# A change to a kernel

A Trainium2 kernel in raw Bass. Each change is traced through the code before it is run; then its result is given, and at the end why.

## The inputs

From the reference program:

~~~python
kernel_name = 'mk_decoder_preln_d4_seqx_r8_ba68d5'
~~~

The reference program's inputs, by name, type and shape:

~~~text
x: float32 [16, 256, 128]
ctx_1024: float32 [16, 64, 128]
mask_BxS2_bf0: bool [16, 64]
L0_attn_w_in: float32 [384, 128]
L0_attn_b_in: float32 [384]
L0_attn_w_out: float32 [128, 128]
L0_attn_b_out: float32 [128]
L0_xattn_Wq: float32 [16, 128, 8]
L0_xattn_bq: float32 [16, 8]
L0_xattn_Wk: float32 [16, 128, 8]
L0_xattn_bk: float32 [16, 8]
L0_xattn_Wv: float32 [16, 128, 8]
L0_xattn_bv: float32 [16, 8]
L0_xattn_Wo: float32 [128, 128]
L0_xattn_bo: float32 [128]
L0_ffn_gate_w: float32 [16, 128]
L0_ffn_Wg: float32 [16, 256, 128]
L0_ffn_Wu: float32 [16, 256, 128]
L0_ffn_Wd: float32 [16, 128, 256]
L0_ffn_Ws_g: float32 [256, 128]
L0_ffn_Ws_u: float32 [256, 128]
L0_ffn_Ws_d: float32 [128, 256]
L1_attn_Wq: float32 [128, 32]
L1_attn_Wk: float32 [128, 32]
L1_attn_Wvdown: float32 [128, 32]
L1_attn_Wvup: float32 [32, 128]
L1_xattn_Wq: float32 [128, 128]
L1_xattn_bq: float32 [128]
L1_xattn_Wkv: float32 [128, 256]
L1_xattn_bkv: float32 [256]
L1_xattn_Wout: float32 [128, 128]
L1_xattn_bout: float32 [128]
L1_ffn_w1: float32 [512, 128]
L1_ffn_b1: float32 [512]
L1_ffn_w2: float32 [128, 512]
L1_ffn_b2: float32 [128]
L2_attn_w_in: float32 [384, 128]
L2_attn_b_in: float32 [384]
L2_attn_w_out: float32 [128, 128]
L2_attn_b_out: float32 [128]
L2_xattn_ln_g: float32 [128]
L2_xattn_ln_b: float32 [128]
L2_xattn_cln_g: float32 [128]
L2_xattn_cln_b: float32 [128]
L2_xattn_Wq: float32 [128, 1024]
L2_xattn_Wkv: float32 [128, 128]
L2_xattn_Wo: float32 [1024, 128]
L2_xattn_Wff1: float32 [128, 1024]
L2_xattn_Wff2: float32 [512, 128]
L2_ffn_W1: float32 [8, 128, 512]
L2_ffn_b1: float32 [8, 512]
L2_ffn_W2: float32 [8, 512, 128]
L2_ffn_b2: float32 [8, 128]
L2_ffn_Wr: float32 [128, 8]
L2_ffn_br: float32 [8]
L3_attn_Wq: float32 [128, 128]
L3_attn_Wk: float32 [128, 128]
L3_attn_Wv: float32 [128, 128]
L3_attn_Wo: float32 [128, 128]
L3_attn_bo: float32 [128]
L3_xattn_Wq: float32 [128, 128]
L3_xattn_bq: float32 [128]
L3_xattn_Wk: float32 [128, 128]
L3_xattn_bk: float32 [128]
L3_xattn_Wv: float32 [128, 128]
L3_xattn_bv: float32 [128]
L3_xattn_Wp: float32 [128, 128]
L3_xattn_bp: float32 [128]
L3_xattn_scale: float32 [1]
L3_ffn_W: float32 [128, 128]
L3_ffn_Wp: float32 [32, 128]
L3_ffn_bp: float32 [32]
L3_ffn_sim: float32 [32, 4]
L3_ffn_temp: float32 [1]
L3_ffn_Wd0: float32 [1, 128]
L3_ffn_Wu0: float32 [128, 1]
L3_ffn_Wd1: float32 [2, 128]
L3_ffn_Wu1: float32 [128, 2]
L3_ffn_Wd2: float32 [4, 128]
L3_ffn_Wu2: float32 [128, 4]
L3_ffn_Wd3: float32 [8, 128]
L3_ffn_Wu3: float32 [128, 8]
~~~

## The kernel

This version passes the check below. Parts that the changes do not touch are left out, as marked.

~~~python
from contextlib import ExitStack
import concourse.bass as bass
from concourse import mybir
F32 = mybir.dt.float32
F16 = mybir.dt.float16
BF16 = mybir.dt.bfloat16
U8 = mybir.dt.uint8
ACT = mybir.ActivationFunctionType
ALU = mybir.AluOpType
X = mybir.AxisListType.X
P = 128
BATCH, SEQ, D = 16, 256, 128
# ... lines 13 to 15 left out
TILES = SEQ // P
BANK = 512
HEADS, HD = 16, 8
QUADS, SLOTS = 4, 4
EXPERTS, CAP, EXP_F = 16, 32, 256
MOE, MOE_H, MOE_C = 8, 512, 4
# ... lines 22 to 28 left out
MHA = {
    "L0a": dict(nq=64, nk=64, ctx=False),
    "L0x": dict(nq=SEQ, nk=KEYS, ctx=True),
    "L1x": dict(nq=SEQ, nk=KEYS, ctx=True),
    "L2a": dict(nq=SEQ, nk=SEQ, ctx=False),
    "L3a": dict(nq=SEQ, nk=SEQ, ctx=False),
    "L3x": dict(nq=SEQ, nk=KEYS, ctx=True),
}
MHA_ORDER = list(MHA)
BIASED = ("L0a", "L0x", "L1x", "L2a", "L3x")
LAYERS = ["L0a", "L0x", "L0f", "L1a", "L1x", "L1f", "L2a", "L2x", "L2f", "L3a", "L3x", "L3f"]
GROUPS = {
    "base": [("ident", 128), ("lo_q", 1), ("lo_k", 1), ("slot", 1), ("part", 3), ("mask_qk", 64), ("mask_kq", 64),
             ("count", 32), ("spread", 512)],
    **{k: [("wq", 128), ("wk", 128), ("wv", 128), ("wo", 128), ("scale", 1)] for k in MHA},
# ... lines 44 to 58 left out
LOAD_ORDER = ["base", "L3x", "L3f", "L2a", "L0a", "L0x", "L0f", "L1a", "L1x", "L2x", "L2f", "L3a"]
def weight_columns():
    at, where, spans = 0, {}, {}
# ... lines 62 to 69 left out
    where, at = {}, 0
# ... lines 71 to 79 left out
        self.sem, self.value, self.reached = sem, {}, 0
# ... lines 81 to 85 left out
    def at(self, *key):
        return self.value[key]
    def hit(self, *key):
        self.reached += 1
        assert self.value[key] == self.reached, (key, self.value[key], self.reached)
        return 1
# ... lines 92 to 95 left out
def norm_vector(nc, dve, link, S, L):
    for t in range(TILES):
        ins = nc.vector.bn_stats(S.stats[:, t], S.x[:, t])
    link(ins)
    for t in range(TILES):
        ins = nc.vector.bn_aggr(S.mv[:, t], S.stats[:, t])
    link(ins)
    nc.vector.tensor_scalar(S.var[:], S.mv[:, 0:TILES, 1], EPS, None, ALU.add).then_inc(S.V.sem, S.V.hit(L, "var"))
    yield
    dve.wait_ge(S.G.sem, S.G.at(L, "rstd"))
    for t in range(TILES):
        ins = nc.vector.tensor_scalar(S.xn[:, t], S.x[:, t], S.mv[:, t, 0:1], S.rstd[:, t:t + 1],
                                      ALU.subtract, ALU.mult)
# ... lines 109 to 122 left out
        ins = nc.tensor.transpose(S.bank(2)[:, t * P:(t + 1) * P], S.xn[:, t], K.ident)
# ... lines 124 to 133 left out
def first_units(c):
    tiles = max(1, c["nq"] // P)
    blocks = [(t, g) for t in range(tiles) for g in range(QUADS)]
    per = min(BANK // c["nk"], len(blocks))
    return [(j, blocks[a:a + per]) for a in range(0, len(blocks), per) for j in range(SLOTS)]
def second_units(c):
    if c["nk"] == 64:
        return [(j, list(range(QUADS)), 0) for j in range(SLOTS)]
# ... lines 142 to 149 stand in the diff
    sets = u2 // max(1, c["nk"] // P)
# ... lines 151 to 157 stand in the diff
        + second_order(c, lambda u: ("s2", u), lambda n: ("pv", n)) + ["oT", "y"],
        gpsimd=["wide"])
def second_order(c, score, value):
    units, tiles = len(second_units(c)), max(1, c["nk"] // P)
    out = []
    for n in range(units // tiles):
        out += [score(n * tiles + k) for k in range(tiles)]
        if n:
            out.append(value(n - 1))
    return out + [value(units // tiles - 1)]
def project(nc, pe, K, S, L, before):
    c = MHA[L]
    T, V, A, W = S.T, S.V, S.A, K.w
    nq, nk, ps = c["nq"], c["nk"], S.ps
    kt = max(1, nk // P)
# ... lines 173 to 178 left out
    for name, w, part, act_in, n in (("q", wq, 0, S.xnT, nq), ("k", wk, 32, src, nk)):
        biased = L in BIASED or name == "k"
        for g in range(QUADS):
            out = ps[:, (0 if name == "q" else 2) * BANK + g * n:][:, 0:n]
            ins = nc.tensor.matmul(out, w[:, g * P:(g + 1) * P], act_in[:, 0:n], start=True, stop=not biased)
            if biased:
                ins = nc.tensor.matmul(out, rows[part:part + 3, g * P:(g + 1) * P], K.ones_bf[part:part + 3, 0:n],
# ... lines 186 to 190 left out
    pe.wait_ge(V.sem, V.at(L, "kop"))
    if nk == 64:
        for half in range(2):
            out = S.misc[64 * half:64 * half + 64, 0:64].rearrange("p (i c) -> p i c", i=2)
            cols = lambda a: a.rearrange("p (i b c) -> p b i c", i=2, b=2)[:, half]
            ins = nc.tensor.matmul(out, src[:, 0:64], cols(W(L, "wv")), start=True, stop=L not in BIASED)
            if L in BIASED:
                ins = nc.tensor.matmul(out, K.ones_bf[64:67, 0:64], cols(rows[64:67, 0:P]), start=False, stop=True)
    for k in range(kt) if nk > 64 else ():
        out = S.misc[:, k * P:(k + 1) * P]
        ins = nc.tensor.matmul(out, src[:, k * P:(k + 1) * P], W(L, "wv"), start=True, stop=L not in BIASED)
        if L in BIASED:
            ins = nc.tensor.matmul(out, K.ones_bf[64:67, 0:P], rows[64:67, 0:P], start=False, stop=True)
    ins.then_inc(T.sem, T.hit(L, "v"))
def output(nc, pe, K, S, L):
    c = MHA[L]
    T, V, A = S.T, S.V, S.A
    qt, mq, rows = max(1, c["nq"] // P), min(c["nq"], P), K.rows[L]
    yield
    yield
    pe.wait_ge(V.sem, V.at(L, "on"))
    for t in range(qt):
        ins = nc.tensor.transpose(S.bank(0)[:, t * P:t * P + mq], S.on[0:mq, t], K.ident[0:mq, 0:mq])
# ... lines 214 to 217 left out
    for t in range(qt):
        out = S.bank(1)[0:mq, t * P:(t + 1) * P]
        nc.tensor.matmul(out, S.oT[:, t * P:t * P + mq], K.w(L, "wo"), start=True, stop=False)
        ins = nc.tensor.matmul(out, K.ones_bf[64:67, 0:mq], rows[64:67, P:2 * P], start=False, stop=True)
# ... lines 222 to 224 left out
def high_parts(nc, act, S, L):
    c = MHA[L]
    T, V, A = S.T, S.V, S.A
    nq, nk = c["nq"], c["nk"]
    yield
    act.wait_ge(T.sem, T.at(L, "q"))
    nc.scalar.activation(S.hi[:, 0:4 * nq], S.ps[:, 0:4 * nq], ACT.Copy).then_inc(A.sem, A.hit(L, "qh"))
    act.wait_ge(T.sem, T.at(L, "k"))
    nc.scalar.activation(S.hi_k[:, 0:4 * nk], S.ps[:, 2 * BANK:2 * BANK + 4 * nk], ACT.Copy)\
# ... lines 234 to 236 left out
def operands(nc, dve, K, S, L):
    c = MHA[L]
    nq, nk = c["nq"], c["nk"]
    V, A = S.V, S.A
# ... lines 241 to 243 left out
    nc.vector.scalar_tensor_tensor(S.qop[:, 0:4 * nq], S.hi[:, 0:4 * nq], K.w("base", "lo_q"),
                                   S.ps[:, 0:4 * nq], ALU.mult, ALU.add).then_inc(V.sem, V.hit(L, "qop"))
    dve.wait_ge(A.sem, A.at(L, "kh"))
    nc.vector.scalar_tensor_tensor(S.kop[:, 0:4 * nk], S.hi_k[:, 0:4 * nk], K.w("base", "lo_k"),
                                   S.ps[:, 2 * BANK:2 * BANK + 4 * nk], ALU.mult, ALU.add)\
        .then_inc(V.sem, V.hit(L, "kop"))
    yield
def output_turned(nc, act, S, L):
    nq = MHA[L]["nq"]
# ... lines 253 to 256 left out
    nc.scalar.activation(S.oT[:, 0:nq], S.bank(0)[:, 0:nq], ACT.Copy).then_inc(S.A.sem, S.A.hit(L, "oTc"))
# ... lines 258 to 260 left out
def mha_tensor(nc, pe, K, S, L, before):
    c = MHA[L]
    T, V, A, W = S.T, S.V, S.A, K.w
    nq, nk, ps = c["nq"], c["nk"], S.ps
    qt, kt, mq, mk = max(1, nq // P), max(1, nk // P), min(nq, P), min(nk, P)
    src = S.ctxT if c["ctx"] else S.xnT
    yield from project(nc, pe, K, S, L, before)
    for u, (j, blocks) in enumerate(first_units(c)):
        bank, r = S.bank(u % 3), slice(32 * j, 32 * j + 32)
        if u >= 3:
            pe.wait_ge(V.sem, V.at(L, "max", u - 3))
        for n, (t, g) in enumerate(blocks):
            out = bank[0:mq, n * nk:(n + 1) * nk]
            ins = nc.tensor.matmul(out, S.qop[r, g * nq + t * P:][:, 0:mq], S.kop[r, g * nk:(g + 1) * nk],
                                   start=True, stop=L != "L1x")
            if L == "L1x":
                ins = nc.tensor.matmul(out, K.ones_bf[r.start:r.start + 1, 0:mq], S.mask_row[r.start:r.start + 1, :],
                                       start=False, stop=True)
        ins.then_inc(T.sem, T.hit(L, "s1", u))
        if u % 2 == 1:
            yield
    yield
    pe.wait_ge(V.sem, V.at(L, "negm"))
    for t in range(qt):
        for g in range(QUADS):
            ins = nc.tensor.transpose(S.misc_h[:, g * nq + t * P:][:, 0:mq], S.nm[0:mq, t, g], K.ident_h[0:mq, 0:mq])
# ... lines 287 to 293 stand in the diff
        if u < banks:
            pe.wait_ge(V.sem, V.at(L, "qmax"))
        elif L == "L0a":
            pe.wait_ge(V.sem, V.at(L, "masked", u - banks))
        else:
            pe.wait_ge(A.sem, A.at(L, "e", u - banks))
        for n, g in enumerate(groups):
            if nk == 64:
                out = bank[64 * (g % 2):64 * (g % 2) + 64, g // 2 * nq:(g // 2 + 1) * nq]
            else:
                out = bank[:, n * nq:(n + 1) * nq]
            ins = nc.tensor.matmul(out, S.kop[r, g * nk + k * P:][:, 0:mk], S.qop[r, g * nq:(g + 1) * nq],
                                   start=True, stop=True)
# ... lines 307 to 330 stand in the diff
            score(n * kt + k)
        if n:
            value(n - 1)
# ... lines 334 to 345 stand in the diff
        yield
    yield
    yield
    yield
    units = second_units(c)
    for u, (j, groups, k) in enumerate(units):
        cols = 2 * nq
        if L == "L0a":
            act.wait_ge(V.sem, V.at(L, "masked", u))
            scores = S.masked[:, u % 2, 0:cols]
        else:
            act.wait_ge(T.sem, T.at(L, "s2", u))
            scores = S.bank(u % banks)[:, 0:cols]
# ... lines 359 to 371 stand in the diff
def mha_vector(nc, dve, link, K, S, L, before):
    c = MHA[L]
    T, V, A = S.T, S.V, S.A
    nq, nk = c["nq"], c["nk"]
    qt, kt, mq, mk = max(1, nq // P), max(1, nk // P), min(nq, P), min(nk, P)
    yield from operands(nc, dve, K, S, L)
    dve.wait_ge(T.sem, T.at(L, "v"))
# ... lines 379 to 386 stand in the diff
        link(nc.vector.tensor_copy(parts[:, :, 0:HD], values))
        ins = nc.vector.tensor_tensor(parts[:, :, 9:9 + HD], values, parts[:, :, 0:HD], ALU.subtract)
    ins.then_inc(V.sem, V.hit(L, "vaug"))
    for u, (j, blocks) in enumerate(first_units(c)):
        dve.wait_ge(T.sem, T.at(L, "s1", u))
        n = len(blocks)
        scores = S.bank(u % 3)[0:mq, 0:n * nk].rearrange("p (n k) -> p n k", k=nk)
        if L == "L0a":
            if u >= 2:
                dve.wait_ge(V.sem, V.at(L, "max", u - 2))
            mask = K.w("base", "mask_qk")[0:mq].unsqueeze(1).to_broadcast([mq, n, nk])
            summed = S.masked[0:mq, u % 2, 0:n * nk].rearrange("p (n k) -> p n k", k=nk)
            nc.vector.tensor_tensor(summed, scores, mask, ALU.add).then_inc(V.sem, V.hit(L, "sum", u))
            dve.wait_ge(V.sem, V.at(L, "sum", u))
            scores = summed
        t0, g0 = blocks[0]
        if n <= QUADS:
            out = S.negm[0:mq, t0, g0:g0 + n, j]
        else:
            out = S.negm[0:mq, :, :, j]
            scores = scores.rearrange("p (t g) k -> p t g k", g=QUADS)
        nc.vector.tensor_reduce(out, scores, X, ALU.max, negate=True).then_inc(V.sem, V.hit(L, "max", u))
# ... lines 409 to 411 left out
    negm = S.negm[0:mq, 0:qt].rearrange("p t g j -> p (t g j)")
    high, rest = (S.nm[0:mq, 0:qt].rearrange("p t g (j s) -> p (t g j) s", s=32)[:, :, n] for n in (24, 25))
    link(nc.vector.tensor_scalar(high, negm, 1.0 / GUARD, None, ALU.mult))
    nc.vector.scalar_tensor_tensor(rest, negm, 1.0 / GUARD, high, ALU.mult, ALU.subtract)\
        .then_inc(V.sem, V.hit(L, "negm"))
    yield
    yield
    dve.wait_ge(T.sem, T.at(L, "mT"))
    nc.vector.tensor_tensor(S.qop[:, 0:4 * nq], S.misc_h[:, 0:4 * nq], S.qop[:, 0:4 * nq], ALU.add)\
        .then_inc(V.sem, V.hit(L, "qmax"))
    yield
    for u, (j, groups, k) in enumerate(second_units(c)):
        if L == "L0a":
            dve.wait_ge(T.sem, T.at(L, "s2", u))
            if u >= 2:
                dve.wait_ge(A.sem, A.at(L, "e", u - 2))
            mask = K.w("base", "mask_kq").unsqueeze(1).to_broadcast([P, 2, nq])
# ... lines 429 to 456 stand in the diff
    nc.vector.tensor_tensor(S.x[0:mq, 0:qt], S.bank(1)[0:mq, 0:qt * P].rearrange("p (t d) -> p t d", d=P),
                            S.x[0:mq, 0:qt], ALU.add).then_inc(V.sem, V.hit(L, "x"))
    yield
def l2a_plan():
    n = len(first_units(MHA["L2a"]))
    return dict(vector=["qop", "kop"] + [("max", u) for u in range(n)] + ["on", "x"],
                scalar=["qh", "kh"] + [("e", u) for u in range(n)] + ["oTc"],
                tensor=["q", "k", "v"] + [("s1", u) for u in range(n)] + ["oT", "y"], gpsimd=["wide"])
def l2a_tensor(nc, pe, K, S, L, before):
    T, V, A = S.T, S.V, S.A
    yield from project(nc, pe, K, S, L, before)
    for u, (j, blocks) in enumerate(first_units(MHA[L])):
# ... lines 469 to 471 left out
        for n, (t, g) in enumerate(blocks):
            ins = nc.tensor.matmul(S.bank(u % 3)[:, n * SEQ:(n + 1) * SEQ], S.qop[r, g * SEQ + t * P:][:, 0:P],
                                   S.kop[r, g * SEQ:(g + 1) * SEQ], start=True, stop=True)
# ... lines 475 to 478 left out
def l2a_scalar(nc, act, K, S, L, before):
    yield from high_parts(nc, act, S, L)
    for u, (j, blocks) in enumerate(first_units(MHA[L])):
        act.wait_ge(S.V.sem, S.V.at(L, "max", u))
        for n, (t, g) in enumerate(blocks):
            ins = nc.scalar.activation(S.e[:, u % 4, n * SEQ:(n + 1) * SEQ], S.bank(u % 3)[:, n * SEQ:(n + 1) * SEQ],
                                       ACT.Exp, bias=S.negm[:, t, g, j:j + 1], accum_out=S.den[:, t, 4 * g + j:][:, 0:1])
# ... lines 486 to 489 left out
def l2a_vector(nc, dve, link, K, S, L, before):
    T, V, A = S.T, S.V, S.A
    yield from operands(nc, dve, K, S, L)
    units = first_units(MHA[L])
    for u, (j, blocks) in enumerate(units):
        dve.wait_ge(T.sem, T.at(L, "s1", u))
        t, g = blocks[0]
        nc.vector.tensor_reduce(S.negm[:, t, g:g + 2, j], S.bank(u % 3).rearrange("p (n k) -> p n k", k=SEQ), X,
# ... lines 498 to 501 left out
    dve.wait_ge(A.sem, A.at(L, "e", len(units) - 1))
    link(nc.vector.reciprocal(S.rden[:], S.den[:]))
    link(nc.vector.tensor_tensor(S.rden[:], S.rden[:], S.den[:], ALU.mult))
    nc.vector.tensor_tensor(S.on[:].rearrange("p t (h d) -> p t h d", d=HD),
                            S.misc[:, 0:SEQ].rearrange("p (t h d) -> p t h d", t=TILES, d=HD),
                            S.rden[:].unsqueeze(3).to_broadcast([P, TILES, HEADS, HD]), ALU.mult)\
        .then_inc(V.sem, V.hit(L, "on"))
# ... lines 509 to 517 left out
def widen(nc, pool, K, S, L):
    for i, name in enumerate(("wq", "wk")):
        ins = nc.gpsimd.tensor_copy(
            S.wide[:, i * 512:(i + 1) * 512].rearrange("p (h r d) -> p h r d", r=4, d=HD)[:, :, 0:3],
            K.w(L, name).rearrange("p (h d) -> p h d", d=HD).unsqueeze(2).to_broadcast([P, HEADS, 3, HD]))
# ... lines 523 to 528 left out
def mha_gpsimd(nc, pool, K, S, L, before):
# ... lines 530 to 532 left out
    for _ in range(11 + len(first_units(c)) // 2 + len(second_units(c)) // max(1, c["nk"] // P)):
        yield
L1A_PLAN = dict(tensor=["qk", "v", "s", "pT", "y"], scalar=["qkc", "e", "pTc"], vector=["vc", "max", "x"], gpsimd=[])
def l1a_tensor(nc, pe, K, S, L, before):
    T, V, A, W = S.T, S.V, S.A, K.w
# ... lines 538 to 543 left out
        ins = nc.tensor.matmul(S.bank(1)[:, t * P:(t + 1) * P], S.xnT[:, t * P:(t + 1) * P], K.wv_1a[:],
                               start=True, stop=True)
# ... lines 546 to 550 left out
        ins = nc.tensor.matmul(S.bank(0)[:, t * SEQ:(t + 1) * SEQ], S.ef[0:32, 1024 + t * P:1024 + (t + 1) * P],
                               S.ef[0:32, 1024 + SEQ:1024 + 2 * SEQ], start=True, stop=True)
# ... lines 553 to 565 left out
    for t in range(TILES):
        for k in range(TILES):
            ins = nc.tensor.matmul(S.misc[:, t * P:(t + 1) * P], S.scratch[:, 1024 + k * SEQ + t * P:][:, 0:P],
# ... lines 569 to 572 left out
def l1a_scalar(nc, act, K, S, L, before):
    T, V, A = S.T, S.V, S.A
# ... lines 575 to 580 left out
    for t in range(TILES):
        ins = nc.scalar.activation(S.scratch[:, 512 + t * SEQ:512 + (t + 1) * SEQ],
                                   S.scratch[:, t * SEQ:(t + 1) * SEQ], ACT.Exp, bias=S.small[:, t:t + 1],
# ... lines 584 to 591 left out
def l1a_vector(nc, dve, link, K, S, L, before):
    T, V, A = S.T, S.V, S.A
# ... lines 594 to 598 left out
    z, zero, masked = S.ef[:, 0:512], S.ef[:, 512:1024], S.scratch[:, 0:512]
    dve.wait_ge(T.sem, T.at(L, "s"))
    link(nc.vector.scalar_tensor_tensor(z, S.bank(0), 32.0 ** -0.5, K.causal[:], ALU.mult, ALU.mult))
    link(nc.vector.tensor_scalar(zero, z, 0.0, LOWEST, ALU.is_equal, ALU.mult))
    link(nc.vector.tensor_tensor(masked, z, zero, ALU.add))
    nc.vector.tensor_reduce(S.small[:, 0:2], masked.rearrange("p (t k) -> p t k", t=TILES), X, ALU.max, negate=True)\
# ... lines 605 to 608 left out
    link(nc.vector.reciprocal(S.small[:, 4:6], S.small[:, 2:4]))
# ... lines 610 to 612 left out
    for t in range(TILES):
        ins = nc.vector.scalar_tensor_tensor(S.x[:, t], S.misc[:, t * P:(t + 1) * P], S.small[:, 4 + t:5 + t],
                                             S.x[:, t], ALU.mult, ALU.add)
# ... lines 616 to 624 left out
def l0f_tensor(nc, pe, K, S, L, before):
    T, V, A, W = S.T, S.V, S.A, K.w
    K.loaded(pe, L)
    pe.wait_ge(A.sem, A.at(before, "xnT"))
    for t in range(TILES):
        ins = nc.tensor.matmul(S.misc[:, t * EXPERTS:(t + 1) * EXPERTS], S.xnT[:, t * P:(t + 1) * P], W(L, "gate"),
# ... lines 631 to 636 left out
        ins = nc.tensor.transpose(S.bank(0)[0:EXPERTS, t * P:(t + 1) * P], S.score[:, t], K.ident)
# ... lines 638 to 642 left out
        ins = nc.tensor.transpose(S.bank(1)[:, t * EXPERTS:(t + 1) * EXPERTS], S.selT[0:EXPERTS, t * P:(t + 1) * P],
                                  K.ident[0:EXPERTS, 0:EXPERTS])
# ... lines 645 to 653 left out
        ins = nc.tensor.matmul(S.bank(0)[0:EXPERTS, 0:SEQ], S.sel_bf[:, k], K.upto[:, k], start=k == 0,
                               stop=k == TILES - 1)
# ... lines 656 to 658 left out
    pe.wait_ge(V.sem, V.at(L, "P"))
    for t in range(TILES):
        ins = nc.tensor.matmul(S.bank(1), S.xn[:, t], S.ef[:, t * 512:(t + 1) * 512], start=t == 0,
                               stop=t == TILES - 1)
    ins.then_inc(T.sem, T.hit(L, "xt"))
    for c in range(4):
        ins = nc.tensor.matmul(S.ps[:, 1024 + c * SEQ:1024 + (c + 1) * SEQ], W("base", "spread")[0:EXPERTS, c * P:(c + 1) * P],
                               S.sT[0:EXPERTS], start=True, stop=True)
# ... lines 667 to 672 left out
        ins = nc.tensor.matmul(S.ps[:, c * SEQ:(c + 1) * SEQ], K.spread_bf[0:EXPERTS, c * P:(c + 1) * P],
                               S.rmT[0:EXPERTS], start=True, stop=True)
# ... lines 675 to 691 left out
        ins = nc.tensor.matmul(S.bank(3)[:, f * SEQ:(f + 1) * SEQ], W(L, "sg")[:, f * P:(f + 1) * P], S.xnT[:],
                               start=True, stop=True)
# ... lines 694 to 706 left out
        ins = nc.tensor.matmul(S.bank(0)[:, f * SEQ:(f + 1) * SEQ], W(L, "su")[:, f * P:(f + 1) * P], S.xnT[:],
                               start=True, stop=True)
# ... lines 709 to 724 left out
def l0f_scalar(nc, act, K, S, L, before):
    T, V, A = S.T, S.V, S.A
# ... lines 727 to 729 left out
    nc.scalar.activation(S.score[:], S.dist[:], ACT.Exp).then_inc(A.sem, A.hit(L, "ex"))
# ... lines 731 to 739 left out
    nc.scalar.activation(S.scratch[:, 1024:2048], S.ps[:, 1024:2048], ACT.Copy).then_inc(A.sem, A.hit(L, "sbc"))
# ... lines 741 to 744 left out
    nc.scalar.activation(S.scratch[:, 1024:2048], S.ps[:, 1024:2048], ACT.Gelu).then_inc(A.sem, A.hit(L, "gl"))
# ... lines 746 to 756 left out
    T, V, A = S.T, S.V, S.A
# ... lines 758 to 778 left out
        link(nc.vector.match_replace(out=S.work[0:EXPERTS, 1 - n % 2], in_to_replace=S.best[0:EXPERTS],
                                     in_values=S.work[0:EXPERTS, n % 2], imm_value=-1.0))
# ... lines 781 to 797 left out
        ins = nc.vector.tensor_tensor(
            S.ef[:, t * 512:(t + 1) * 512].rearrange("p (e s) -> p e s", s=CAP),
            K.w("base", "count").unsqueeze(1).to_broadcast([P, EXPERTS, CAP]),
            S.rank[:, t].unsqueeze(2).to_broadcast([P, EXPERTS, CAP]), ALU.is_equal)
    ins.then_inc(V.sem, V.hit(L, "P"))
# ... lines 803 to 835 left out
    T, V, A = S.T, S.V, S.A
# ... lines 837 to 839 left out
        ins = nc.tensor.matmul(S.ps[:, c * SEQ:(c + 1) * SEQ], K.w1q[:, c * P:(c + 1) * P], S.hi_bf[:, 0:SEQ],
                               start=True, stop=True)
# ... lines 842 to 851 left out
        ins = nc.tensor.matmul(out, K.ones_bf[0:1, 0:P], K.b2q[0:1], start=False, stop=True)
# ... lines 853 to 855 left out
def l1f_scalar(nc, act, K, S, L, before):
    T, V, A = S.T, S.V, S.A
    yield
    yield
    for n in range(2):
        act.wait_ge(T.sem, T.at(L, "up%d" % n))
        for c in (2 * n, 2 * n + 1):
            ins = nc.scalar.activation(S.scratch[:, c * SEQ:(c + 1) * SEQ], S.ps[:, c * SEQ:(c + 1) * SEQ], ACT.Relu,
                                       bias=K.b1q[:, c:c + 1], scale=1.0 / 64)
# ... lines 865 to 867 left out
def l1f_vector(nc, dve, link, K, S, L, before):
    T, V, A = S.T, S.V, S.A
# ... lines 870 to 876 left out
    for n in range(2):
        dve.wait_ge(A.sem, A.at(L, "r%d" % n))
        part = slice(n * 512, (n + 1) * 512)
# ... lines 880 to 887 left out
        ins = nc.vector.scalar_tensor_tensor(S.x[:, t], S.misc[:, t * P:(t + 1) * P], 1.0 / 1024, S.x[:, t],
                                             ALU.mult, ALU.add)
# ... lines 890 to 907 left out
def l2x_tensor(nc, pe, K, S, L, before):
    T, V, A, W = S.T, S.V, S.A, K.w
# ... lines 910 to 936 left out
    for u in range(4):
        t, half = u // 2, u % 2
        r = slice(64 * half, 64 * half + 64)
        pe.wait_ge(A.sem, A.at(L, "qc", 1))
        if u == 0:
            pe.wait_ge(V.sem, V.at(L, "vaug"))
# ... lines 943 to 951 left out
    pe.wait_ge(V.sem, V.at(L, "negm"))
    for t in range(TILES):
        ins = nc.tensor.transpose(S.misc_bf[:, t * P:(t + 1) * P], S.nm2[:, t].rearrange("p j s -> p (j s)"),
                                  K.ident_bf)
# ... lines 956 to 963 left out
        for half in range(2):
# ... lines 965 to 973 left out
    for t in range(TILES):
# ... lines 975 to 985 left out
        pe.wait_ge(V.sem, V.at(L, "on", 3 * t + 2))
# ... lines 987 to 1014 left out
def l2x_scalar(nc, act, K, S, L, before):
    T, V, A, W = S.T, S.V, S.A, K.w
# ... lines 1017 to 1025 left out
    nc.scalar.activation(S.kT[:], S.misc[:, 0:KEYS], ACT.Copy).then_inc(A.sem, A.hit(L, "kc"))
# ... lines 1027 to 1037 left out
    for u in range(4):
        act.wait_ge(T.sem, T.at(L, "s2", u))
        nc.scalar.activation(S.e[:, u], S.bank(u % 3), ACT.Exp, scale=64.0 ** -0.5).then_inc(A.sem, A.hit(L, "e", u))
        if u % 2:
            yield
    for t in range(TILES):
# ... lines 1044 to 1046 left out
        nc.scalar.activation(S.oT2_all(t), S.ps[:, 0:1024], ACT.Copy).then_inc(A.sem, A.hit(L, "oT%d" % t))
# ... lines 1048 to 1056 left out
def l2x_vector(nc, dve, link, K, S, L, before):
    T, V, A = S.T, S.V, S.A
# ... lines 1059 to 1065 left out
    nc.vector.tensor_scalar(S.var3[:], S.mv[:, :, 1], EPS, None, ALU.add).then_inc(V.sem, V.hit(L, "var2"))
# ... lines 1067 to 1071 left out
    nc.vector.tensor_scalar(S.cn[0:KEYS], S.ctx[0:KEYS], S.mv[0:KEYS, 2, 0:1], S.rstd3[0:KEYS, 2:3],
                            ALU.subtract, ALU.mult).then_inc(V.sem, V.hit(L, "xn2"))
# ... lines 1074 to 1078 left out
    nc.vector.tensor_copy(S.vpair[64:128, 65:129], S.bank(0)[64:128, 0:64]).then_inc(V.sem, V.hit(L, "vaug"))
# ... lines 1080 to 1089 left out
    nc.vector.tensor_tensor(S.nm2[:, :, :, 8:16], S.negm2[:], S.nm2[:, :, :, 0:8], ALU.subtract)\
        .then_inc(V.sem, V.hit(L, "negm"))
    for _ in range(5):
        yield
    for t in range(TILES):
        yield
        for n, (a0, a1) in enumerate(PAIR_BANKS):
# ... lines 1097 to 1100 left out
            nc.vector.tensor_tensor(
                S.scratch[:, t * 1024 + a0 * P:t * 1024 + a1 * P].rearrange("p (h d) -> p h d", d=64), o[:, :, 0:64],
                S.small[:, 0:m].unsqueeze(2).to_broadcast([P, m, 64]), ALU.mult).then_inc(V.sem, V.hit(L, "on", 3 * t + n))
            dve.wait_ge(V.sem, V.at(L, "on", 3 * t + n))
# ... lines 1105 to 1122 left out
def l2f_tensor(nc, pe, K, S, L, before):
    T, V, A, W = S.T, S.V, S.A, K.w
# ... lines 1125 to 1130 left out
        ins = nc.tensor.matmul(out, K.ones_bf[96:99, 0:P], rows[96:99, 0:MOE], start=False, stop=True)
    ins.then_inc(T.sem, T.hit(L, "lg"))
    yield
    def down(e):
# ... lines 1135 to 1139 left out
        part = 32 * (e // 4)
# ... lines 1141 to 1165 left out
def l2f_scalar(nc, act, K, S, L, before):
    T, V, A, W = S.T, S.V, S.A, K.w
    act.wait_ge(V.sem, V.at(L, "d"))
    nc.scalar.activation(S.gate[:], S.gate_d[:], ACT.Exp).then_inc(A.sem, A.hit(L, "ex"))
    yield
    for e in range(MOE):
        for i in range(2):
# ... lines 1173 to 1176 left out
            for c in range(2):
                ins = nc.scalar.activation(S.scratch[:, (e % 2) * 1024 + (2 * i + c) * SEQ:][:, 0:SEQ],
                                           S.bank(n % 3)[:, c * SEQ:(c + 1) * SEQ], ACT.Gelu,
                                           bias=W(L, "b1")[:, e * MOE_C + 2 * i + c:][:, 0:1])
# ... lines 1181 to 1186 left out
    T, V, A = S.T, S.V, S.A
# ... lines 1188 to 1190 left out
        ins = nc.vector.max(S.best8[:, t], S.logit[:, t])
# ... lines 1192 to 1221 left out
def l3f_gpsimd(nc, pool, K, S, L, before):
# ... lines 1223 to 1225 left out
    nc.gpsimd.tensor_tensor(S.small[:, 2:4], S.small[:, 0:2], K.half[:], ALU.pow).then_inc(S.G.sem, S.G.hit(L, "nrm"))
    for _ in range(8):
        yield
def l3f_tensor(nc, pe, K, S, L, before):
    T, V, A, W = S.T, S.V, S.A, K.w
# ... lines 1231 to 1238 left out
    for t in range(TILES):
# ... lines 1240 to 1243 left out
        ins = nc.tensor.matmul(S.misc[:, 15 * t:15 * t + 15], S.xnT[:, tok], W(L, "down"), start=True, stop=True)
# ... lines 1245 to 1249 left out
        ins = nc.tensor.transpose(S.bank(0)[0:15, t * P:(t + 1) * P], S.scratch[:, 1024 + 15 * t:1024 + 15 * t + 15],
                                  K.ident)
# ... lines 1252 to 1258 left out
        ins = nc.tensor.matmul(S.bank(1)[:, tok], S.scratch[0:15, 512 + t * P:][:, 0:P], W(L, "up")[0:15],
                               start=False, stop=True)
# ... lines 1261 to 1263 left out
def l3f_scalar(nc, act, K, S, L, before):
    T, V, A, W = S.T, S.V, S.A, K.w
    yield
    act.wait_ge(T.sem, T.at(L, "pj"))
    nc.scalar.activation(S.scratch[0:32, 0:SEQ], S.bank(0)[0:32, 0:SEQ], ACT.Identity, bias=W(L, "bp")[0:32])\
# ... lines 1269 to 1272 left out
    nc.scalar.activation(S.top4[:, 1], S.top4[:, 0], ACT.Exp).then_inc(A.sem, A.hit(L, "ex"))
# ... lines 1274 to 1279 left out
def l3f_vector(nc, dve, link, K, S, L, before):
    T, V, A = S.T, S.V, S.A
# ... lines 1282 to 1295 left out
    link(nc.vector.reciprocal(S.small[:, 6:8], S.small[:, 4:6]))
    link(nc.vector.tensor_tensor(lg, raw[:, :, 0:4], S.small[:, 6:8].unsqueeze(2).to_broadcast([P, 2, 4]), ALU.mult))
    link(nc.vector.tensor_tensor(lg, lg, K.route[:].unsqueeze(1).to_broadcast([P, 2, 4]), ALU.mult))
    link(nc.vector.tensor_reduce(S.small[:, 8:10], lg, X, ALU.max, negate=True))
    nc.vector.tensor_tensor(lg, lg, S.small[:, 8:10].unsqueeze(2).to_broadcast([P, 2, 4]), ALU.add)\
# ... lines 1301 to 1303 left out
    first, seen = S.top4[:, 3], S.small[:, 10:12].unsqueeze(2)
# ... lines 1305 to 1312 left out
    link(nc.vector.tensor_reduce(S.small[:, 12:14], ex, X, ALU.add))
    link(nc.vector.reciprocal(S.small[:, 14:16], S.small[:, 12:14]))
    link(nc.vector.tensor_tensor(first, first, ex, ALU.mult))
    link(nc.vector.tensor_tensor(first, first, S.small[:, 14:16].unsqueeze(2).to_broadcast([P, 2, 4]), ALU.mult))
    z = S.misc[:, 0:30].rearrange("p (t r) -> p t r", t=TILES)
    zs = S.scratch[:, 1024:1054].rearrange("p (t r) -> p t r", t=TILES)
    at = 0
    for e, r in enumerate(RANKS):
        ins = nc.vector.tensor_tensor(zs[:, :, at:at + r], z[:, :, at:at + r],
                                      first[:, :, e:e + 1].to_broadcast([P, 2, r]), ALU.mult)
# ... lines 1323 to 1342 left out
def decoder(nc, x, ctx, ctx_t, mask_row, mask_col, weights, raw, sel2, upto, causal, out):
    where, spans, columns = weight_columns()
    with ExitStack() as stack:
        def sb(name, shape, dt=F32):
            return stack.enter_context(nc.sbuf_tensor(name, shape, dt))
        def sem(name):
            return stack.enter_context(nc.semaphore(name))
# ... lines 1350 to 1353 left out
        K.causal = sb("causal", [P, TILES * SEQ], BF16)
# ... lines 1355 to 1357 left out
        K.ident_h = sb("ident_h", [P, P], F16)
# ... lines 1359 to 1362 left out
        K.half = sb("half", [P, 2])
# ... lines 1364 to 1386 left out
        for n in range(STREAMS):
            S = Stream()
            def tile(name, shape, dt=F32):
                return sb("%s_%d" % (name, n), shape, dt)
            S.x = x_sb[:, n]
            S.xn, S.xnT = tile("xn", [P, TILES, P]), tile("xnT", [P, SEQ])
            ops = tile("operands", [P, 2048], F16)
            S.qop, S.kop = ops[:, 0:1024], ops[:, 1024:2048]
            S.kop_bf = ops[:, 1024:2048].bitcast(BF16)
            ops32 = ops[:, :].bitcast(F32)
            S.wide = tile("wide", [P, 1024])
            S.e = tile("e", [P, 4, 512])
            S.ef = S.e[:, :, :].rearrange("p a b -> p (a b)")
            S.scratch = tile("scratch", [P, 2048])
# ... lines 1401 to 1413 stand in the diff
            S.rden, S.den = tile("rden", [P, TILES, HEADS]), tile("den", [P, TILES, HEADS])
            S.ctx, S.ctxT = tile("ctx", [KEYS, P]), tile("ctxT", [P, KEYS])
            S.cn, S.cnT, S.kT = tile("cn", [KEYS, P]), tile("cnT", [P, KEYS]), tile("kT", [P, KEYS])
            S.vpair = tile("vpair", [P, 130])
            S.mask_row_u8, S.mask_col_u8 = tile("mask_row_u8", [P, KEYS], U8), tile("mask_col_u8", [P, 1], U8)
            S.mask_row, S.mask_col = tile("mask_row", [P, KEYS], BF16), tile("mask_col", [P, 1])
            S.stats, S.mv = tile("stats", [P, 3, 6]), tile("mv", [P, 3, 2])
            S.var, S.rstd, S.var3, S.rstd3 = (tile("var", [P, 2]), tile("rstd", [P, 2]), tile("var3", [P, 3]),
# ... lines 1422 to 1431 left out
            S.ps = stack.enter_context(nc.psum_tensor("ps_%d" % n, [P, 4 * BANK], F32))
            S.bank = lambda i, ps=S.ps: ps[:, i * BANK:(i + 1) * BANK]
            S.misc = S.bank(3)
            S.misc_bf, S.misc_h = S.misc.bitcast(BF16), S.misc.bitcast(F16)
# ... lines 1436 to 1453 left out
        setup(nc, K, streams, w, weights_sb, spans, weights_loaded, weights, raw, (sel2, upto, causal), consts_loaded,
              setup_chain, setup_tensor, setup_scalar, setup_done, pool_ready, first_inputs)
        steps = {}
        def run(kind, eng, link=None):
# ... lines 1458 to 1498 left out
        with nc.Fori(0, ROUNDS) as r:
            with nc.Block() as block:
                @block.sync
                def _(sp):
                    for n, S in enumerate(streams):
# ... lines 1504 to 1507 left out
                    for n, S in enumerate(streams):
# ... lines 1509 to 1524 left out
                    def link(ins):
                        links[0] += 1
                        ins.then_inc(chain, 1)
                        dve.wait_ge(chain, links[0])
# ... lines 1529 to 1537 left out
def setup(nc, K, streams, w, weights_sb, spans, weights_loaded, weights, raw, consts, consts_loaded,
# ... lines 1539 to 1542 left out
        at, n = raw_at[key]
        return streams[at // RAW_HALF].scratch[:, at % RAW_HALF:at % RAW_HALF + n]
    with nc.Block() as block:
        @block.sync
        def _(sp):
            for g in LOAD_ORDER:
                a, b = spans[g]
                sp.dma_start(weights_sb[:, a:b], weights[:, a:b]).then_inc(weights_loaded[g], 16)
                if g == "base":
                    for dst, src in zip((K.sel2, K.upto, K.causal), consts):
                        sp.dma_start(dst[:], src).then_inc(consts_loaded, 16)
                    for n, S in enumerate(streams):
# ... lines 1555 to 1558 left out
        def _(pool):
            nc.gpsimd.memset(K.neg_half[:], -0.5)
            nc.gpsimd.memset(K.neg_half3[:], -0.5)
            nc.gpsimd.memset(K.half[:], 0.5)
            nc.gpsimd.memset(K.half4[:], 0.5).then_inc(pool_ready, 1)
            for S in streams:
# ... lines 1565 to 1567 left out
                nc.gpsimd.memset(S.vaug[:, :, :, HD], 1.0)
                nc.gpsimd.memset(S.vaug[:, :, :, 2 * HD + 1], 0.0)
# ... lines 1570 to 1585 left out
        def _(act):
            K.loaded(act, "L3f")
            act.wait_ge(setup_chain, 2 + 6 * STREAMS)
            nc.scalar.activation(K.route_scale[:], K.temp_cut[:], ACT.Exp).then_inc(setup_scalar, 1)
        @block.vector
        def _(dve):
            links = [0]
            def link(ins):
                links[0] += 1
                ins.then_inc(setup_chain, 1)
                dve.wait_ge(setup_chain, links[0])
            for g in early:
                K.loaded(dve, g)
            link(nc.vector.memset(K.ones[:], 1.0))
# ... lines 1600 to 1606 stand in the diff
            link(nc.vector.tensor_scalar(K.temp_cut[:], w("L3f", "temp"), HOTTEST, None, ALU.min))
            link(nc.vector.tensor_tensor(K.sim2[0:32], w("L3f", "sim")[0:32], w("L3f", "sim")[0:32], ALU.mult))
            dve.wait_ge(setup_tensor, 2)
            nc.vector.tensor_copy(K.tmp[:, 0:4], streams[0].bank(1)[:, 0:4]).then_inc(setup_done, 1)
            dve.wait_ge(setup_done, 2)
            link(nc.vector.tensor_scalar(K.tmp[:, 0:4], K.tmp[:, 4:8], 1e-12, None, ALU.max))
            link(nc.vector.reciprocal(K.tmp[:, 4:8], K.tmp[:, 0:4]))
            dve.wait_ge(setup_scalar, 1)
            link(nc.vector.tensor_scalar(K.route[:], K.tmp[:, 4:8], K.route_scale[:, 0:1], None, ALU.mult))
            link(nc.vector.tensor_copy(K.wv_1a[:], streams[0].bank(0)[:, 0:P]))
            link(nc.vector.tensor_scalar(w("L3x", "wq"), w("L3x", "wq"), w("L3x", "scale"), None, ALU.mult))
            dve.wait_ge(consts_loaded, 16 * (3 + STREAMS))
            for a in (w("L2a", "wq"), raw_sb("L2a", "rows")[0:3, 0:P]):
                link(nc.vector.tensor_scalar(a, a, HD ** -0.5, None, ALU.mult))
            link(nc.vector.tensor_scalar(raw_sb("L3x", "rows")[0:3, 0:P], raw_sb("L3x", "rows")[0:3, 0:P],
                                         w("L3x", "scale")[0:3], None, ALU.mult))
            for L in (*MHA, "L2f"):
                src = raw_sb(L, "rows")
                n = src.shape[1]
                part, rest, total = (streams[0].ef[:, i * 512:i * 512 + n] for i in range(3))
                bf = streams[1].ef[:, 0:256].bitcast(BF16)[:, 0:n]
                link(nc.vector.tensor_copy(rest, src))
                for i in range(3):
                    link(nc.vector.tensor_copy(bf, rest))
                    link(nc.vector.tensor_copy(part, bf))
                    link(nc.vector.tensor_tensor(rest, rest, part, ALU.subtract))
                    if i == 0:
                        link(nc.vector.tensor_scalar(total, part, w("base", "part")[:, 0:1], None, ALU.mult))
                    else:
                        link(nc.vector.scalar_tensor_tensor(total, part, w("base", "part")[:, i:i + 1], total,
                                                            ALU.mult, ALU.add))
# ... lines 1638 to 1640 left out
                for p in (0, 32):
                    copies = K.rows[L][p:p + 3].rearrange("p (h r d) -> p h r d", r=4, d=HD)
                    link(nc.vector.memset(copies[:, :, 3], 0.0))
                    link(nc.vector.tensor_copy(
                        copies[:, :, 0:3], total[p:p + 3, 0:P].rearrange("p (h d) -> p h d", d=HD).unsqueeze(2)
                        .to_broadcast([3, HEADS, 3, HD])))
                link(nc.vector.memset(copies[0:1, :, 3, 0:2], GUARD))
                link(nc.vector.tensor_copy(K.rows[L][64:67, 0:256], total[64:67]))
            for src, dst, n, part, factor in (("w1", K.w1q, 512, P, 1.0), ("w2", K.w2q, 512, P, 1.0),
                                              ("b1", K.b1q, 4, P, 0.25), ("b2", K.b2q, P, 1, 16.0)):
                a, b = streams[0].ef[0:part, 0:n], streams[0].ef[0:part, 1024:1024 + n]
                link(nc.vector.tensor_scalar(a, raw_sb("L1f", src)[0:part], 64.0, 127.0, ALU.mult, ALU.min))
                link(nc.vector.tensor_scalar(b, a, -128.0, ROUND, ALU.max, ALU.add))
                link(nc.vector.tensor_scalar(dst[0:part], b, -ROUND, factor, ALU.add, ALU.mult))
# ... lines 1655 to 1658 left out
def packed_weights(v, np):
# ... lines 1660 to 1664 left out
        to, at = (out, where[group, name]) if (group, name) in where else (raw, raw_at[group, name])
        to[row:row + a.shape[0], at[0] + col:at[0] + col + a.shape[1]] = a
    put("base", "ident", np.eye(P))
    rep = (np.arange(P) // HD) % 4
# ... lines 1669 to 1674 left out
    for n in range(3):
        put("base", "part", (np.arange(P) % 32 == n)[:, None], col=n)
    put("base", "count", np.tile(np.arange(1, CAP + 1), (P, 1)))
    cols = np.arange(512)
    put("base", "spread", np.arange(EXPERTS)[:, None] == (cols // CAP)[None, :])
    def mha(L, wq, wk, wv, wo, bq=None, bk=None, bv=None, bo=None):
# ... lines 1681 to 1686 left out
    mha("L0a", w[0:P].T, w[P:2 * P].T, w[2 * P:].T, v["L0_attn_w_out"].T, b[0:P], b[P:2 * P], b[2 * P:], v["L0_attn_b_out"])
# ... lines 1688 to 1693 left out
    w = v["L2_attn_w_in"].reshape(HEADS, 3, HD, P).transpose(1, 3, 0, 2).reshape(3, P, P)
    b = v["L2_attn_b_in"].reshape(HEADS, 3, HD).transpose(1, 0, 2).reshape(3, P)
    mha("L2a", w[0], w[1], w[2], v["L2_attn_w_out"].T, b[0], b[1], b[2], v["L2_attn_b_out"])
    mha("L3a", v["L3_attn_Wq"].T, v["L3_attn_Wk"].T, v["L3_attn_Wv"].T, v["L3_attn_Wo"].T, bo=v["L3_attn_bo"])
    mha("L3x", v["L3_xattn_Wq"].T, v["L3_xattn_Wk"].T, v["L3_xattn_Wv"].T, v["L3_xattn_Wp"].T, v["L3_xattn_bq"],
        v["L3_xattn_bk"], v["L3_xattn_bv"], v["L3_xattn_bp"])
    put("L3x", "scale", np.broadcast_to(v["L3_xattn_scale"], (P, 1)))
# ... lines 1701 to 1739 left out
    at = 0
    for e, r in enumerate(RANKS):
# ... lines 1742 to 1745 left out
def kernel(**inputs):
# ... lines 1747 to 1754 left out
    mask = v["mask_BxS2_bf0"]
    part = _np.arange(P)
    sel2 = _np.zeros((P, 8, 64), _ml.bfloat16)
    for a in range(8):
        sel2[(part % 64 == a) | (part % 64 == 8 + a), a] = 1
    upto = (_np.arange(SEQ).reshape(TILES, P).T[:, :, None] <= _np.arange(SEQ)).astype(_ml.bfloat16)
    order = _np.array([4 * i + r for r in range(4) for i in range(64)])
    causal = (order.reshape(TILES, P).T[:, :, None] >= order).astype(_ml.bfloat16).reshape(P, TILES * SEQ)
    weights, raw = packed_weights(v, _np)
    arrays = {
        "x": x, "ctx": ctx, "ctx_t": ctx.transpose(0, 2, 1), "mask_row": _np.broadcast_to(mask[:, None], (BATCH, P, KEYS)),
        "mask_col": _np.concatenate([mask, mask], 1)[:, :, None], "weights": weights, "raw": raw, "sel2": sel2, "upto": upto,
        "causal": causal,
# ... lines 1768 to 1778 left out
~~~

## The check

Each version is built for the chip and then run in the instruction-level simulator with its race detector on. The run must end, and the outputs must be finite and agree with the reference within bounds. A version can fail by a data race, a semaphore race, a deadlock, NaN or inf, wrong values, a read of memory that it has not written, or a refusal by the build. The simulator fills memory that was never written with NaN and refuses most reads of bytes that still belong to an earlier tile.

## Change 1, to the kernel above

~~~diff
--- before.py
+++ after.py
@@ -142,8 +142,7 @@
     per = min(BANK // c["nq"], QUADS)
     return [(j, list(range(a, a + per)), k) for a in range(0, QUADS, per) for j in range(SLOTS)
             for k in range(max(1, c["nk"] // P))]
-def second_banks(c):
-    return 3 if c["nk"] == 64 else 2
+SECOND_BANKS = 2
 def mha_plan(L):
     c = MHA[L]
     u1, u2 = len(first_units(c)), len(second_units(c))
@@ -151,7 +150,7 @@
     causal = L == "L0a"
     masked1 = [("sum", u) if part == 0 else ("max", u) for u in range(u1) for part in ((0, 1) if causal else (1,))]
     return dict(
-        vector=["qop", "kop", "vaug"] + masked1 + ["negm", "qmax"] + [("masked", u) for u in range(u2) if causal] + [("rest", u) for u in range(u2) if c["nk"] > 64]
+        vector=["qop", "kop", "vaug"] + masked1 + ["negm", "qmax"] + [k for u in range(u2) for k in ([("masked", u)] if causal else []) + [("rest", u)]]
         + ["on", "x"],
         scalar=["qh", "kh"] + [("e", u) for u in range(u2)] + ["oTc"],
         tensor=["q", "k", "v"] + [("s1", u) for u in range(u1)] + ["mT"]
@@ -287,7 +286,7 @@
     ins.then_inc(T.sem, T.hit(L, "mT"))
     yield
     yield
-    units, banks = second_units(c), second_banks(c)
+    units, banks = second_units(c), SECOND_BANKS
     def score(u):
         j, groups, k = units[u]
         bank, r = S.bank(u % banks), slice(32 * j, 32 * j + 32)
@@ -307,24 +306,21 @@
         ins.then_inc(T.sem, T.hit(L, "s2", u))
     def value(n):
         j, groups, _ = units[n * kt]
-        if nk == 64:
-            pe.wait_ge(A.sem, A.at(L, "e", n))
-            for i in range(2):
-                for t in range(qt):
-                    out = S.misc[0:mq, t * 144 + (8 * i + j) * 9:][:, 0:72].rearrange("p (b d) -> p b d", b=2)
-                    ins = nc.tensor.matmul(out[:, :, 0:9], S.e[:, n % 4, i * nq + t * P:][:, 0:mq],
-                                           S.vstack[:, 4 * i + j].rearrange("p (b d) -> p b d", b=2),
-                                           start=True, stop=True)
-        else:
-            pe.wait_ge(V.sem, V.at(L, "rest", n * kt + kt - 1))
-            for i, g in enumerate(groups):
-                for t in range(qt):
-                    out = S.ps[:, (2 + t) * BANK + (4 * g + j) * 18:][:, 0:18]
-                    for k in range(kt):
-                        for part in range(2):
-                            e = S.e_pair[:, (n * kt + k) % 4, part, i * nq + t * P:][:, 0:P]
-                            ins = nc.tensor.matmul(out, e, S.vaug[:, k, 4 * g + j], start=k == 0 and part == 0,
-                                                   stop=k == kt - 1 and part == 1)
+        pe.wait_ge(V.sem, V.at(L, "rest", n * kt + kt - 1))
+        for i in range(2):
+            for t in range(qt):
+                if nk == 64:
+                    out = S.ps[0:mq, (2 + t) * BANK + (8 * i + j) * 18:][:, 0:144]\
+                        .rearrange("p (b d) -> p b d", b=2)[:, :, 0:18]
+                else:
+                    out = S.ps[:, (2 + t) * BANK + (4 * groups[i] + j) * 18:][:, 0:18]
+                for k in range(kt):
+                    values = (S.vstack[:, 4 * i + j].rearrange("p (b d) -> p b d", b=2) if nk == 64
+                              else S.vaug[:, k, 4 * groups[i] + j])
+                    for part in range(2):
+                        e = S.e_pair[:, (n * kt + k) % 4, part, i * nq + t * P:][:, 0:mq]
+                        ins = nc.tensor.matmul(out, e, values, start=k == 0 and part == 0,
+                                               stop=k == kt - 1 and part == 1)
         ins.then_inc(T.sem, T.hit(L, "pv", n))
     for n in range(len(units) // kt):
         for k in range(kt):
@@ -334,12 +330,15 @@
         yield
     value(len(units) // kt - 1)
     yield from output(nc, pe, K, S, L)
+def whole(S, L, u, cols):
+    at = 256 if L == "L0a" else 0
+    return S.masked[:, u % 2, at:at + cols]
 def mha_scalar(nc, act, K, S, L, before):
     c = MHA[L]
     T, V, A = S.T, S.V, S.A
     nq, nk = c["nq"], c["nk"]
     kt = max(1, nk // P)
-    banks = second_banks(c)
+    banks = SECOND_BANKS
     scale = 1.0 if L == "L3x" else HD ** -0.5
     yield from high_parts(nc, act, S, L)
     for u in range(1, len(first_units(c)), 2):
@@ -359,13 +358,11 @@
         if u >= 4:
             act.wait_ge(T.sem, T.at(L, "pv", (u - 4) // kt))
         bias = S.mask_col[:, 0:1] if L == "L1x" else 0.0
-        out = S.e[:, u % 4, 0:cols]
-        if nk > 64:
-            nc.scalar.activation(S.e_pair[:, u % 4, 0], scores, ACT.Exp, scale=scale)
-            out = S.whole[:, u % 2]
-            if u >= 2:
-                act.wait_ge(V.sem, V.at(L, "rest", u - 2))
-        nc.scalar.activation(out, scores, ACT.Exp, bias=bias, scale=scale).then_inc(A.sem, A.hit(L, "e", u))
+        nc.scalar.activation(S.e_pair[:, u % 4, 0, 0:cols], scores, ACT.Exp, bias=bias, scale=scale)
+        if u >= 2:
+            act.wait_ge(V.sem, V.at(L, "rest", u - 2))
+        nc.scalar.activation(whole(S, L, u, cols), scores, ACT.Exp, bias=bias, scale=scale)\
+            .then_inc(A.sem, A.hit(L, "e", u))
         if k == kt - 1:
             yield
     yield from output_turned(nc, act, S, L)
@@ -379,8 +376,10 @@
     if nk == 64:
         for half in range(2):
             r = slice(64 * half, 64 * half + 64)
-            ins = nc.vector.tensor_copy(S.vstack[r, :, 9 * half:9 * half + HD],
-                                        S.misc[r, 0:64].rearrange("p (n d) -> p n d", d=HD))
+            values = S.misc[r, 0:64].rearrange("p (n d) -> p n d", d=HD)
+            high, rest = (S.vstack[r, :, at:at + HD] for at in (18 * half, 18 * half + 9))
+            link(nc.vector.tensor_copy(high, values))
+            ins = nc.vector.tensor_tensor(rest, values, high, ALU.subtract)
     else:
         values = S.misc[:, 0:kt * P].rearrange("p (k d) -> p k d", d=HD)
         parts = S.vaug[:].rearrange("p k h d -> p (k h) d")
@@ -429,28 +428,25 @@
             nc.vector.tensor_tensor(S.masked[:, u % 2, 0:2 * nq].rearrange("p (n q) -> p n q", q=nq),
                                     S.bank(u % 3)[:, 0:2 * nq].rearrange("p (n q) -> p n q", q=nq), mask, ALU.add)\
                 .then_inc(V.sem, V.hit(L, "masked", u))
-        if nk > 64:
-            dve.wait_ge(A.sem, A.at(L, "e", u))
-            nc.vector.tensor_tensor(S.e_pair[:, u % 4, 1], S.whole[:, u % 2], S.e_pair[:, u % 4, 0], ALU.subtract)\
-                .then_inc(V.sem, V.hit(L, "rest", u))
+        dve.wait_ge(A.sem, A.at(L, "e", u))
+        nc.vector.tensor_tensor(S.e_pair[:, u % 4, 1, 0:2 * nq], whole(S, L, u, 2 * nq),
+                                S.e_pair[:, u % 4, 0, 0:2 * nq], ALU.subtract).then_inc(V.sem, V.hit(L, "rest", u))
         if k == kt - 1:
             yield
     yield
     dve.wait_ge(T.sem, T.at(L, "pv", len(second_units(c)) // kt - 1))
     on = S.on[0:mq, 0:qt].rearrange("p t (h d) -> p t h d", d=HD)
-    if nk > 64:
-        o = S.ps[:, 2 * BANK:4 * BANK].rearrange("p (t c) -> p t c", t=2)[:, :, 0:18 * HEADS]\
-            .rearrange("p t (h d) -> p t h d", d=18)
-        link(nc.vector.tensor_scalar(S.rden[:], o[:, :, :, HD], 1e-8, None, ALU.add))
-        link(nc.vector.reciprocal(S.rden[:], S.rden[:]))
-        link(nc.vector.tensor_copy(on, o[:, :, :, 9:9 + HD]))
-        link(nc.vector.tensor_tensor(on, o[:, :, :, 0:HD], on, ALU.add))
-        o = on
-    else:
-        o = S.misc[0:mq, 0:qt * 144].rearrange("p (t h d) -> p t h d", t=qt, d=9)
-        link(nc.vector.reciprocal(S.rden[0:mq, 0:qt], o[:, :, :, HD]))
-    nc.vector.tensor_tensor(on, o[:, :, :, 0:HD], S.rden[0:mq, 0:qt].unsqueeze(3).to_broadcast([mq, qt, HEADS, HD]),
-                            ALU.mult).then_inc(V.sem, V.hit(L, "on"))
+    o = S.ps[0:mq, 2 * BANK:4 * BANK].rearrange("p (t c) -> p t c", t=2)[:, 0:qt, 0:18 * HEADS]\
+        .rearrange("p t (h d) -> p t h d", d=18)
+    den, rden = o[:, :, :, HD], S.rden[0:mq, 0:qt]
+    if L == "L3a":
+        link(nc.vector.tensor_scalar(rden, den, 1e-8, None, ALU.add))
+        den = rden
+    link(nc.vector.reciprocal(rden, den))
+    link(nc.vector.tensor_copy(on, o[:, :, :, 9:9 + HD]))
+    link(nc.vector.tensor_tensor(on, o[:, :, :, 0:HD], on, ALU.add))
+    nc.vector.tensor_tensor(on, on, rden.unsqueeze(3).to_broadcast([mq, qt, HEADS, HD]), ALU.mult)\
+        .then_inc(V.sem, V.hit(L, "on"))
     for _ in range(4):
         yield
     dve.wait_ge(T.sem, T.at(L, "y"))
@@ -1401,13 +1397,12 @@
             S.hi, S.hi_bf = S.scratch[:, 1536:2048].bitcast(F16), S.scratch[:, 1536:2048].bitcast(BF16)
             S.hi_k = S.scratch[:, 1024:1536].bitcast(F16)
             S.masked = S.scratch[:, 0:1024].rearrange("p (a b) -> p a b", a=2)
-            S.whole = S.masked
             S.e_pair = S.ef.bitcast(F16).rearrange("p (u h n) -> p u h n", u=4, h=2)
             S.on, S.oT = tile("on", [P, TILES, P]), tile("oT", [P, SEQ])
             S.xn2, S.xn2T = S.on, S.oT
             S.oT2_all = lambda t, a=ops32, b=S.ef: (a, b)[t][:, 0:1024]
             S.oT2 = lambda t, i, f=S.oT2_all: f(t)[:, i * P:(i + 1) * P]
-            S.vaug, S.vstack = tile("vaug", [P, TILES, HEADS, 2 * (HD + 1)], F16), tile("vstack", [P, HEADS // 2, 2 * (HD + 1)])
+            S.vaug, S.vstack = tile("vaug", [P, TILES, HEADS, 2 * (HD + 1)], F16), tile("vstack", [P, HEADS // 2, 4 * (HD + 1)], F16)
             S.negm, S.negm2 = tile("negm", [P, TILES, QUADS, SLOTS]), tile("negm2", [P, TILES, 2, 8])
             S.nm, S.nm2 = tile("nm", [P, TILES, QUADS, P], F16), tile("nm2", [P, TILES, 2, 64], BF16)
             S.nmT = tile("nmT", [P, SEQ], BF16)
@@ -1600,7 +1595,7 @@
             for S in streams:
                 link(nc.vector.memset(S.vstack[:], 0.0))
                 for half in range(2):
-                    link(nc.vector.memset(S.vstack[64 * half:64 * half + 64, :, 9 * half + HD:9 * half + HD + 1], 1.0))
+                    link(nc.vector.memset(S.vstack[64 * half:64 * half + 64, :, 18 * half + HD:18 * half + HD + 1], 1.0))
                 link(nc.vector.memset(S.vpair[:], 0.0))
                 link(nc.vector.memset(S.vpair[0:64, 64:65], 1.0))
                 link(nc.vector.memset(S.vpair[64:128, 129:130], 1.0))
~~~

### Trace

1. The hunks, in order.
 - `second_banks` becomes `SECOND_BANKS = 2` for every attention layer (PSUM banks 0 and 1).
 - `mha_plan`: `("rest", u)` joins the vector plan for every layer, after `("masked", u)` on L0a.
 - `mha_tensor`: `banks` is 2, and `value` uses one two-part path. It waits on `rest`, reads `S.e_pair` and `S.vstack` or `S.vaug`, and writes banks 2 and 3 instead of `S.misc`.
 - `whole(...)` replaces `S.whole`: `S.masked[:, u % 2]`, at column 256 on L0a.
 - `mha_scalar`: both exponentials run for all layers.
 - `mha_vector`: `vstack` is filled as high and rest; `rest` is computed for all layers; the normalisation is unified.
 - Tiles: `vstack` becomes [128, 8, 36] F16, `S.whole` goes, and the memset of ones moves to `18 * half + HD`.

2. Unit counts. For L0a, nq = nk = 64, so `second_units` gives 4 units (j = 0..3, all four groups, k = 0), with kt = qt = 1 and mq = 64. For L0x, L1x and L3x, `mask_col` joins two masks into 128 partitions, so KEYS is 64. There nq = 256, per = 2, and 8 units result. L3a has nk = 256, kt = 2, and already used this path with two banks.

3. Plan order against hits. Vector on L0a emits masked 0, rest 0, masked 1, rest 1, and so on. The plan comprehension lists `[("masked", u)] + [("rest", u)]` per u, which is the same order. Other layers list rest 0..7, as emitted. This closes.

4. Is there a cycle of waits on L0a? PE issues score 0, score 1, value 0, score 2, value 1, score 3, value 2, value 3. Score 2 waits on masked 0 and score 3 on masked 1. Value n waits on rest n, rest n waits on e n, e n waits on masked n, and masked n waits on s2 n, which precedes value n on PE. For u >= 2, scalar waits on rest u-2 and vector on e u-2, both earlier. On 8-unit layers, e 4 waits on pv 0, which needs only rest 0. No cycle appears.

5. Are `vstack` bytes and shapes right? Each entry has 36 elements: high at 0..7, one at 8, rest at 9..16, zero at 17 for half 0; the same at 18..35 for half 1, across partitions 64..127. `memset(S.vstack[:], 0.0)` and the moved memset write the remaining places before use. `link(nc.vector.tensor_copy(high, values))` orders the subtraction behind the copy. The subtraction has one PSUM input and one SBUF input, which the PSUM page of the Trainium skill permits for VectorE. Both matmul operands are F16.

6. Output columns of `value`: the start is (8i + j) * 18, at most 11 * 18 = 198, plus 144 makes 342 <= 512. Two blocks of 18 lie 72 apart, so head 8i + 4b + j lands at 18 times its number. The reader's `(h d)` with d = 18 matches. For kt = 1 each output has part 0 with start and part 1 without, consecutively on PE, so a later clear of the bits in that bank does not harm a finished group.

7. Do `masked` and `whole` collide on L0a? Masked scores take columns 0..127 of slot u % 2, and whole takes 256..383 of the same 512-column slot. Reuse of masked waits on e u-2, and reuse of whole waits on rest u-2. They are disjoint and ordered. On other layers whole takes 0..511, and nothing else in this stage uses `masked`.

8. Which bank holds the scores, and which bank does each consumer read? PE: `bank, r = S.bank(u % banks)` with banks = 2 gives 0, 1, 0, 1. Scalar on the non-L0a layers reads `S.bank(u % banks)`, also 2. For L0a the consumer is vector, and its unchanged line reads `S.bank(u % 3)[:, 0:2 * nq]`, giving 0, 1, 2, 0. Until this change `second_banks` returned 3 for nk = 64, so the two agreed. Now:
 - u = 0: written in bank 0, read from bank 0.
 - u = 1: bank 1 and bank 1.
 - u = 2: written in bank 0, read from bank 2.
 - u = 3: written in bank 1, read from bank 0, which holds unit 2's scores.

9. What is in bank 2 at u = 2? Columns 0..127 on all partitions were written by the k projection (`(0 if name == "q" else 2) * BANK`, 4 * 64 columns). Parts were overwritten by the first scores of unit 2, and then by value 0. So the read is of written, finite data, not of unwritten memory.

10. Is that wrong read ordered against PE? Value 1 is i = 0, 1 with j = 1 and t = 0. It writes rows 0..63 of bank 2, columns 18..35 and 90..107 for i = 0, inside the 0..127 that masked 2 reads. Its waits:
 - PE after score 2: `pe.wait_ge(V.sem, V.at(L, "rest", 1))`, then value 1 writes.
 - Vector after rest 1: `dve.wait_ge(T.sem, T.at(L, "s2", 2))` and a wait on e 0, then masked 2 reads.
 Rest 1 precedes masked 2 on vector, so PE's wait does not cover the read. s2 2 precedes value 1 on PE, so vector's wait does not cover the write. Pv 1 is awaited by neither before this point; the final pv wait comes later. Nothing orders the pair. Both become ready as soon as rest 1 and s2 2 are met, so they fall at nearly the same time. They overlap in bytes, and the PSUM page of the Trainium skill also names a TensorE write against a VectorE access in one bank and quadrant as a collision.

11. The other pairs: value 0 precedes s2 2 on PE, so it is ordered before masked 2. Value 2 waits on rest 2, which follows masked 2 on vector. Masked 3 reads bank 0; PE writes that bank again only after `on`. So value 1 against masked 2 is the unordered pair.

12. Values too: units 2 and 3 exponentiate the wrong scores, so heads of slots 2 and 3 in L0a would be wrong on every schedule.

13. The normalisation reads banks 2 and 3 after the last pv. L0a uses qt = 1, so `[:, 0:qt]` stays in bank 2. The 1e-8 remains for L3a alone. The links order each vector step.

14. Weighing: the stale `u % 3` in the L0a mask addition meets the new value outputs in bank 2 in the first layer. The forecast is a data race between TensorE's value 1 write and VectorE's masked 2 read, found during the run and before any comparison of the wrong values.

Verdict before the run: it fails with a data race (chance of passing: 3 in 100).

### Result

The version failed with a data race.

~~~text
PsumBankConflict: PSUM bank conflict (core 0): PE WRITE(ps_0) and the earlier DVE READ(ps_0) both use PSUM bank 2, partitions 0-31, and nothing orders them: the earlier instruction is DVE instruction #208 and engine PE is only synchronized with DVE instructions through #207.
Prior Instruction I-4271 : DVE TensorTensor wait:S[scalar_done_0]>=4 out=[dt.float32@scratch_0_set:[[2048, 128], [1, 128]]] in=[dt.float32@ps_0_set+1024:[[2048, 128], [1, 128]], dt.float32@weights_sb_set+198:[[29341, 128], [0, 2], [1, 64]]] op=AluOpType.add  update:S[vector_done_0]++1
Current Instruction I-628 :  PE Matmult wait:S[vector_done_0]>=19 out=[dt.float32@ps_0_set+1042:[[2048, 64], [72, 2], [1, 18]]] in=[dt.float16@vstack_0_set+36:[[288, 128], [1, 36]], dt.float16@e_0_set+1024:[[4096, 128], [1, 64]]] start_tensor_calc=True stop_tensor_calc=False tile_size=(128, 64) tile_position=(0, 0) 
~~~

## Trying a fix

Steps 8 to 10 found it: DVE instruction #208, reading ps_0 from +1024, is L0a's masked 2 on bank 2 through `u % 3`; the PE write at +1042 is value 1. Scoring and its reader must share `SECOND_BANKS`; the first-stage `u % 3` lines already match.

~~~diff
--- before.py
+++ after.py
@@ -427,5 +427,5 @@
             mask = K.w("base", "mask_kq").unsqueeze(1).to_broadcast([P, 2, nq])
             nc.vector.tensor_tensor(S.masked[:, u % 2, 0:2 * nq].rearrange("p (n q) -> p n q", q=nq),
-                                    S.bank(u % 3)[:, 0:2 * nq].rearrange("p (n q) -> p n q", q=nq), mask, ALU.add)\
+                                    S.bank(u % SECOND_BANKS)[:, 0:2 * nq].rearrange("p (n q) -> p n q", q=nq), mask, ALU.add)\
                 .then_inc(V.sem, V.hit(L, "masked", u))
         dve.wait_ge(A.sem, A.at(L, "e", u))
~~~

The mask addition now reads banks 0, 1, 0, 1, as PE writes them, and never bank 2. Score 2 waits on masked 0 and score 3 on masked 1, so reuse is ordered, and units 2 and 3 get their own scores. No wait, count or space changes. The remaining risk is a later fault in the shared two-part path for the layers with 64 keys, which the early stop hid; its shapes and waits appear sound. Chance of passing: 90 in 100.

The patched version passed the check.

The pass confirms that the patched version runs without a race and with values in bounds; it was not run on a chip. The patch cures the fault: `masked` now reads the bank that the score of the same unit wrote, so the wrong scores of step 12 go too. It adds no wait and gives up no part of the change. The printed code shows no other place to mend.

## Why change 1 failed

The deciding rule comes from the message and from the PSUM page of the Trainium skill: accesses by two engines to one bank and quadrant need an order. Before the change, `second_banks` gave 3 for nk = 64, which matched the reader, and values went to `S.misc`, bank 3.

A chip would be harmed: if the two accesses meet in time, a collision error is raised and the read mostly returns wrong data. By the code, units 2 and 3 use the wrong scores whatever the timing (not run).

The trace in hindsight. The forecast before the run was right. Steps 8 to 10 decided it, and the message names the pair of step 10.

False steps:
- Step 2, "8 units result": `second_units` returns one unit per slot for nk = 64, so L0x, L1x and L3x have 4; L3a has 16.
- Step 3, "Other layers list rest 0..7": they list 0..3, and 0..15 on L3a.
- Step 4, "On 8-unit layers, e 4 waits on pv 0, which needs only rest 0": of the layers that run `mha_scalar`, only L3a has e 4, and its pv 0 waits for rest 1. No cycle follows.

The second fault, the wrong scores of step 12, is removed in the patched version by the same line.

To carry over. When a change alters how many PSUM banks a score buffer rotates through, check every reader's modulus against the writer's, including the branch of a single layer. Then check which new writer has taken the bank that a stale reader still visits.
